# A change to a kernel

A Trainium2 kernel in Tile. Each change is traced through the code before it is run; then its result is given, and at the end why.

## The inputs

From the reference program:

~~~python
kernel_name = 'mk_xattn_seq_d2_seqx_r4_999e5a'
~~~

The reference program's inputs, by name, type and shape:

~~~text
x: float32 [1, 2048, 256]
ctx_768: float32 [1, 1601, 192]
L0_xattn_W_proj: float32 [192, 256]
L0_xattn_b_proj: float32 [256]
L0_xattn_g_state: float32 [256]
L0_xattn_beta_state: float32 [256]
L0_xattn_g_input: float32 [256]
L0_xattn_beta_input: float32 [256]
L0_xattn_g_out: float32 [256]
L0_xattn_beta_out: float32 [256]
L0_xattn_W_u: float32 [512, 256]
L0_xattn_b_u: float32 [256]
L0_xattn_W_r: float32 [512, 256]
L0_xattn_b_r: float32 [256]
L0_xattn_W_n: float32 [512, 256]
L0_xattn_b_n: float32 [256]
L1_xattn_ln1_g: float32 [256]
L1_xattn_ln1_b: float32 [256]
L1_xattn_ln2_g: float32 [256]
L1_xattn_ln2_b: float32 [256]
L1_xattn_ln3_g: float32 [256]
L1_xattn_ln3_b: float32 [256]
L1_xattn_sa_wq: float32 [256, 256]
L1_xattn_sa_bq: float32 [256]
L1_xattn_sa_wk: float32 [256, 256]
L1_xattn_sa_bk: float32 [256]
L1_xattn_sa_wv: float32 [256, 256]
L1_xattn_sa_bv: float32 [256]
L1_xattn_sa_wo: float32 [256, 256]
L1_xattn_sa_bo: float32 [256]
L1_xattn_ca_wq: float32 [256, 256]
L1_xattn_ca_bq: float32 [256]
L1_xattn_ca_wk: float32 [256, 192]
L1_xattn_ca_bk: float32 [256]
L1_xattn_ca_wv: float32 [256, 192]
L1_xattn_ca_bv: float32 [256]
L1_xattn_ca_wo: float32 [256, 256]
L1_xattn_ca_bo: float32 [256]
L1_xattn_mlp_w1: float32 [1024, 256]
L1_xattn_mlp_b1: float32 [1024]
L1_xattn_mlp_w2: float32 [256, 1024]
L1_xattn_mlp_b2: float32 [256]
~~~

## The kernel

This version passes the check below.

~~~python
from contextlib import ExitStack
import concourse.bass as bass
import concourse.tile as tile
from concourse import mybir
from concourse._compat import with_exitstack
from concourse.masks import make_identity
F32 = mybir.dt.float32
AF = mybir.ActivationFunctionType
ALU = mybir.AluOpType
AX = mybir.AxisListType
PSUM = bass.MemoryType.PSUM
P = 128
S = 2048
D = 256
L = 1601
C = 192
CK = 96
HEADS = 16
HD = 16
HP = 32
G = 4
DP = HEADS * HP
FF = 1024
NT = S // P
QB = 512
NQB = S // QB
EPS = 1e-5
_COLS = {}
_n = 0
for _name, _w in (
    ("b_proj", 2), ("g_state", 2), ("beta_state", 2), ("g_input", 2), ("beta_input", 2), ("b_r", 2),
    ("ln1_g", 2), ("ln1_b", 2), ("ln2_g", 2), ("ln2_b", 2), ("ln3_g", 2), ("ln3_b", 2),
    ("sa_bq", 4), ("sa_bk", 4), ("ca_bq", 4), ("ca_bk", 4), ("mlp_b1", 8),
):
    _COLS[_name] = (_n, _w)
    _n += _w
NCOLS = _n
_ROWS = {}
_n = 0
for _name, _w in (
    ("b_proj", D), ("b_u", D), ("b_n", D), ("g_out", D), ("beta_out", D),
    ("sa_bv", DP), ("sa_bo", D), ("ca_bv", DP), ("ca_bo", D), ("mlp_b2", D),
):
    _ROWS[_name] = (_n, _w)
    _n += _w
NROWS = _n
def chunks(n, step):
    return [(i, min(step, n - i)) for i in range(0, n, step)]
def even_blocks(n, parts):
    out, at = [], 0
    for i in range(parts):
        w = n // parts + (i < n % parts)
        out.append((at, w))
        at += w
    return out
@with_exitstack
def xattn_kernel(
    ctx: ExitStack,
    tc: tile.TileContext,
    x, xT, ctxT, cols, rows,
    w_proj, w_u, w_r, w_n,
    sa_wq, sa_wk, sa_wv, sa_wo,
    ca_wq, ca_wk, ca_wv, ca_wo,
    mlp_w1, mlp_w2,
    out,
):
    nc = tc.nc
    const = ctx.enter_context(tc.tile_pool(name="const", bufs=1))
    small = ctx.enter_context(tc.tile_pool(name="small", bufs=2))
    w_prep = tc.alloc_tile_pool(name="w_prep", bufs=1, side="right")
    p0 = tc.alloc_tile_pool(name="p0", bufs=1, side="right")
    l0 = ExitStack()
    pa = l0.enter_context(tc.tile_pool(name="pa", bufs=1, side="right"))
    ctx_sb = pa.tile([CK, 2, L], F32, name="ctx_sb")
    w_proj_sb = pa.tile([CK, 2, D], F32, name="w_proj_sb")
    nc.sync.dma_start(w_proj_sb, w_proj.rearrange("(c p) n -> p c n", p=CK))
    for n0, nw in even_blocks(L, 4):
        nc.sync.dma_start(
            ctx_sb[:, :, n0 : n0 + nw],
            ctxT.rearrange("(c p) n -> p c n", p=CK)[:, :, n0 : n0 + nw],
        )
    cols_sb = const.tile([P, NCOLS], F32, name="cols_sb")
    nc.scalar.dma_start(cols_sb, cols)
    first_rows = _ROWS["sa_bv"][0]
    rows_sb = const.tile([P, NROWS - first_rows], F32, name="rows_sb")
    rows_of = {False: (rows_sb, first_rows)}
    ident = const.tile([P, P], F32, name="ident")
    make_identity(nc, ident)
    res = const.tile([P, NT, D], F32, name="res")
    def col(name, i):
        at, _ = _COLS[name]
        return cols_sb[:, at + i : at + i + 1]
    def row(name, p=P):
        at, w = _ROWS[name]
        t, base = rows_of[at < first_rows]
        return t[:p, at - base : at - base + w]
    def load_weights(pool, w, p, name, queue=nc.gpsimd):
        k, n = w.shape
        t = pool.tile([p, k // p, n], F32, name=name)
        queue.dma_start(t, w.rearrange("(c p) n -> p c n", p=p))
        return t
    def load_compact(pool, w, p, name, queue=nc.gpsimd):
        k, n = w.shape
        stage = w_prep.tile([p, k // p, n], F32, name="stage")
        queue.dma_start(stage, w.rearrange("(c p) n -> p c n", p=p))
        t = pool.tile([p, k // p, D], F32, name=name)
        for c in range(k // p):
            nc.gpsimd.tensor_copy(
                t[:, c, :].rearrange("p (h w) -> p h w", w=HD),
                stage[:, c, :].rearrange("p (h w) -> p h w", w=HP)[:, :, :HD],
            )
        return t
    def norm_stats(mv, src, t):
        st = small.tile([P, 6], F32, name="bn_st", bufs=4)
        nc.vector.bn_stats(st, src)
        nc.vector.bn_aggr(mv[:, t, :], st)
    def inverse_root(var, name, n=4, bufs=2, keep=None):
        keep = keep or kept
        v, y, a = (small.tile([P, n], F32, name=f"{name}_{x}", bufs=bufs) for x in "vya")
        i32 = mybir.dt.int32
        keep(nc.vector.tensor_scalar_add(v, var, EPS))
        keep(
            nc.vector.tensor_scalar(
                y.bitcast(i32), v.bitcast(i32), -0.5, float(0x5F3759DF), ALU.mult, ALU.add
            )
        )
        for _ in range(3):
            keep(nc.gpsimd.tensor_mul(a, y, y))
            keep(nc.gpsimd.tensor_mul(a, a, v))
            keep(nc.gpsimd.tensor_scalar(a, a, -0.5, 1.5, ALU.mult, ALU.add))
            keep(nc.gpsimd.tensor_mul(y, y, a))
        return y
    LC = chunks(L, P)
    l0_rows = p0.tile([P, first_rows], F32, name="l0_rows")
    rows_of[True] = (l0_rows, 0)
    routed = p0.tile([P, NT, D], F32, name="routed")
    mv_r = p0.tile([P, NT, 2], F32, name="mv_r")
    mv_x = p0.tile([P, NT, 2], F32, name="mv_x")
    pw = l0.enter_context(tc.tile_pool(name="pw", bufs=2, side="right"))
    xT_sb = pa.tile([P, 2, S], F32, name="xT_sb")
    tokT = pa.tile([P, 2, L], F32, name="tokT")
    tok = pa.tile([P, len(LC), D], F32, name="tok")
    for c in range(2):
        nc.sync.dma_start(xT_sb[:, c, :], xT[c * P : (c + 1) * P, :])
    nc.sync.dma_start(l0_rows, rows[:first_rows].partition_broadcast(P))
    for t4 in range(4):
        nc.sync.dma_start(
            res[:, t4 * 4 : (t4 + 1) * 4, :],
            x[t4 * QB : (t4 + 1) * QB, :].rearrange("(t p) d -> p t d", p=P),
        )
    w_u_sb = load_weights(p0, w_u, P, "w_u_sb", nc.sync)
    w_r_sb = load_weights(p0, w_r, P, "w_r_sb", nc.sync)
    w_n_sb = load_weights(p0, w_n, P, "w_n_sb", nc.sync)
    nc.sync.dma_start(rows_sb, rows[first_rows:].partition_broadcast(P))
    sa_wk_sb = load_compact(w_prep, sa_wk, P, "sa_wk_sb", nc.sync)
    sa_wv_sb = load_compact(w_prep, sa_wv, P, "sa_wv_sb", nc.sync)
    ca_wk_sb = load_compact(w_prep, ca_wk, CK, "ca_wk_sb", nc.sync)
    ca_wv_sb = load_compact(w_prep, ca_wv, CK, "ca_wv_sb", nc.sync)
    ps_s = l0.enter_context(tc.tile_pool(name="ps_s", bufs=1, space=PSUM))
    ps = tc.alloc_tile_pool(name="ps_tok", bufs=4, space=PSUM)
    warm = pa.tile([P, QB], F32, name="warm")
    nc.vector.memset(warm, 0.0)
    pt = ps.tile([P, QB], F32, name="tok_ps")
    for _ in range(3):
        nc.tensor.matmul(pt, warm[:, :P], warm, start=True, stop=True)
    for n0, nw in even_blocks(L, 4):
        for m in range(2):
            pt = ps.tile([P, QB], F32, name="tok_ps")
            for c in range(2):
                nc.tensor.matmul(
                    pt[:, :nw],
                    w_proj_sb[:, c, m * P : (m + 1) * P],
                    ctx_sb[:, c, n0 : n0 + nw],
                    start=(c == 0),
                    stop=(c == 1),
                )
            nc.scalar.activation(
                tokT[:, m, n0 : n0 + nw], pt[:, :nw], AF.Identity, bias=col("b_proj", m)
            )
    def l0_scores(t):
        sc = ps_s.tile([P, 4 * QB], F32, name="l0_sc")
        for n0, nw in chunks(L, QB):
            for c in range(2):
                nc.tensor.matmul(
                    sc[:, n0 : n0 + nw],
                    xT_sb[:, c, t * P : (t + 1) * P],
                    tokT[:, c, n0 : n0 + nw],
                    start=(c == 0),
                    stop=(c == 1),
                )
        nmx = small.tile([P, 1], F32, name="l0_nmx")
        nc.vector.tensor_reduce(nmx, sc[:, :L], AX.X, ALU.max, negate=True)
        nc.vector.tensor_scalar_mul(nmx, nmx, 1.0 / 16.0)
        pr = pw.tile([P, L], F32, name="l0_p")
        den = small.tile([P, 1], F32, name="l0_den")
        nc.scalar.activation(
            pr, sc[:, :L], AF.Exp, bias=nmx, scale=1.0 / 16.0, accum_out=den
        )
        rden = small.tile([P, 1], F32, name="l0_rden")
        nc.vector.reciprocal(rden, den)
        return pr, rden
    got = l0_scores(0)
    for i, (k0, kw) in enumerate(LC):
        pt = ps.tile([P, QB], F32, name="tok_ps")
        for c in range(2):
            nc.tensor.matmul(
                pt[:kw, :D],
                ctx_sb[:, c, k0 : k0 + kw],
                w_proj_sb[:, c, :],
                start=(c == 0),
                stop=(c == 1),
            )
        nc.vector.tensor_add(tok[:kw, i, :], pt[:kw, :D], row("b_proj", kw))
    ps.release()
    ps_t = l0.enter_context(tc.tile_pool(name="ps_t", bufs=3, space=PSUM))
    ps_r = l0.enter_context(tc.tile_pool(name="ps_r", bufs=1, space=PSUM))
    def l0_values(t, pr, rden):
        pT = pw.tile([P, len(LC), P], F32, name="l0_pT")
        for c0, cw in chunks(len(LC), 4):
            tp = ps_t.tile([P, 4, P], F32, name="l0_tp")
            for i in range(cw):
                k0, kw = LC[c0 + i]
                nc.tensor.transpose(tp[:kw, i, :], pr[:, k0 : k0 + kw], ident)
            full = [i for i in range(cw) if LC[c0 + i][1] == P]
            if full:
                if c0 >= 8:
                    nc.vector.tensor_copy(pT[:, c0 : c0 + len(full), :], tp[:, : len(full), :])
                else:
                    nc.scalar.copy(pT[:, c0 : c0 + len(full), :], tp[:, : len(full), :])
            for i in range(len(full), cw):
                kw = LC[c0 + i][1]
                nc.vector.tensor_copy(pT[:kw, c0 + i, :], tp[:kw, i, :])
        rp = ps_r.tile([P, D], F32, name="l0_rp")
        for i, (k0, kw) in enumerate(LC):
            nc.tensor.matmul(
                rp,
                pT[:kw, i, :],
                tok[:kw, i, :],
                start=(i == 0),
                stop=(i == len(LC) - 1),
            )
        nc.vector.tensor_scalar_mul(routed[:, t, :], rp, rden)
        norm_stats(mv_r, routed[:, t, :], t)
        norm_stats(mv_x, res[:, t, :], t)
    pend = (0, *got)
    for t in range(1, NT):
        got = l0_scores(t)
        l0_values(*pend)
        pend = (t, *got)
    l0_values(*pend)
    l0.close()
    def kept(ins):
        tc.keep_in_program_order(ins)
        return ins
    def mm(out_, lhsT, rhs, **kw):
        kept(nc.tensor.matmul(out_, lhsT, rhs, **kw))
    def transpose(out_, in_):
        kept(nc.tensor.transpose(out_, in_, ident))
    KCS = {"sa": chunks(S, P), "ca": chunks(L, P)}
    WV = HD + 1
    VW = HEADS * WV + HP - WV
    def heads(ap, w):
        return ap.rearrange("p (h w) -> p h w", w=w)
    def load_wo(pool, w, name):
        t = pool.tile([P, G // 2, D], F32, name=name)
        v = w.rearrange("(pr hf j w) n -> hf j w pr n", hf=2, j=4, w=HP)
        for hf in range(2):
            for j in range(4):
                r = j * HP + hf * HD
                nc.gpsimd.dma_start(t[r : r + HD, :, :], v[hf, j, :HD])
        return t
    ps_row = ctx.enter_context(tc.tile_pool(name="ps_row", bufs=7, space=PSUM))
    ps_av = ctx.enter_context(tc.tile_pool(name="ps_av", bufs=1, space=PSUM))
    def bank():
        return ps_row.tile([P, QB], F32, name="bank")
    sa_pool = tc.alloc_tile_pool(name="sa_pool", bufs=1)
    hT_sa = sa_pool.tile([P, 2, S], F32, name="hT_sa")
    k_sa = sa_pool.tile([P, G, S], F32, name="k_sa")
    v_sa = sa_pool.tile([P, len(KCS["sa"]), VW], F32, name="v_sa")
    kt, vt, wqs, wos = {"sa": k_sa}, {"sa": v_sa}, {}, {}
    wqs["sa"] = load_compact(sa_pool, sa_wq, P, "sa_wq_sb")
    wos["sa"] = load_wo(sa_pool, sa_wo, "sa_wo_sb")
    bias8 = sa_pool.tile([P, 4 * G - 1], F32, name="bias8")
    b0 = _COLS["sa_bq"][0]
    for hf in range(2):
        for j in range(4):
            r = (hf * 4 + j) * HD
            nc.sync.dma_start(
                bias8[r : r + HD, :], cols[j * HP : j * HP + HD, b0 + hf : b0 + hf + 4 * G - 1]
            )
    def bias_of(name, pr):
        at = _COLS[name][0] - b0 + 2 * pr
        return bias8[:, at : at + 1]
    def spread(queue, dst, src, hf):
        for j in range(4):
            r = (hf * 4 + j) * HD
            queue.dma_start(dst[j * HP : j * HP + HD], src[r : r + HD])
    one = sa_pool.tile([P, 1], F32, name="one")
    nc.gpsimd.memset(one, 1.0)
    nc.gpsimd.memset(v_sa, 1.0)
    lead = tc.alloc_tile_pool(name="lead", bufs=1)
    shs, qa_bufs = [], []
    for i in range(2):
        sh = lead.tile([P, HP], F32, name=f"sh{i}")
        nc.gpsimd.memset(sh, 0.0)
        shs.append(sh)
    for i in range(3):
        qa = lead.tile([P, QB], F32, name=f"qa{i}")
        nc.gpsimd.memset(qa, 0.0)
        qa_bufs.append(qa)
    zero = lead.tile([4, QB], F32, name="zero")
    nc.gpsimd.memset(zero, 0.0)
    ITEMS = [
        (pre, qb, g)
        for pre, qb in (
            ("sa", 0), ("sa", 1), ("ca", 0), ("sa", 2), ("ca", 1), ("sa", 3), ("ca", 2), ("ca", 3),
        )
        for g in range(G)
    ]
    START = []
    for pre, _, _ in ITEMS:
        START.append(START[-1][0] + START[-1][1] if START else 0)
        START[-1] = (START[-1], len(KCS[pre]))
    NU = START[-1][0] + START[-1][1]
    groups = [(n, i) for n in range(len(ITEMS)) for i in range(START[n][1])]
    AHEAD = START[0][1] + 4
    ORDER = (
        "m0 s21 s22 m3 m3 s11 s00 a0h m1 s02 s03 m0 m3 s01 s12 a0h s10 s32 m1 s13 s30 m2 m1 a1 "
        "s20 m2 s23 m1 m0 m2 m3 a2 s31 s33 m2 m0 a3"
    ).split()
    FURTHER = (0, 1, 2, 0)
    qas, q8s, mxps, oTs, hTs = {}, {}, {}, {}, {"sa": {}, "ca": {}}
    at = {}
    def later(u, step):
        at.setdefault(min(u, NU), []).append(step)
    def q_project(n):
        pre, qb, g = ITEMS[n]
        if g % 2 == 0:
            src = hT_sa[:, :, qb * QB : (qb + 1) * QB] if pre == "sa" else hTs["ca"][qb]
            pq = bank()
            for c in range(2):
                mm(
                    pq,
                    wqs[pre][:, c, g // 2 * P : (g // 2 + 1) * P],
                    src[:, c, :],
                    start=(c == 0),
                    stop=(c == 1),
                )
            q8s[n // 2] = lead.tile([P, QB], F32, name="q8")
            kept(
                nc.scalar.activation(
                    q8s[n // 2], pq, AF.Identity, bias=bias_of(f"{pre}_bq", g // 2)
                )
            )
        qas[n] = qa_bufs[n % 3]
        mxps[n] = lead.tile([P, 4, 4, 4], F32, name="mxp", bufs=3)
        spread(nc.sync, qas[n], q8s[n // 2], g % 2)
        nc.sync.dma_start(qas[n].rearrange("(j w) n -> w j n", w=HP)[HD], zero)
    def mx_block(n, i, j):
        pre, qb, g = ITEMS[n]
        r = slice(j * HP, (j + 1) * HP)
        full = len(KCS[pre]) // 4
        mx = bank()
        if i < 4 * full:
            kb, qt = divmod(i, 4)
            mm(
                mx,
                qas[n][r, qt * P : (qt + 1) * P],
                kt[pre][r, g, kb * QB : (kb + 1) * QB],
                start=True,
                stop=True,
            )
            kept(nc.vector.tensor_reduce(mxps[n][:, j, qt, kb : kb + 1], mx, AX.X, ALU.max))
        else:
            left = L - full * QB
            for qt in range(4):
                mm(
                    mx[:, qt * left : (qt + 1) * left],
                    qas[n][r, qt * P : (qt + 1) * P],
                    kt[pre][r, g, full * QB :],
                    start=True,
                    stop=True,
                    skip_group_check=True,
                )
            kept(
                nc.vector.tensor_reduce(
                    mxps[n][:, j, :, full],
                    mx[:, : 4 * left].rearrange("p (t k) -> p t k", t=4),
                    AX.X,
                    ALU.max,
                )
            )
    def mx_finish(n):
        sh = shs[n % 2]
        kept(
            nc.vector.tensor_reduce(
                sh[:, :16].rearrange("p (j t) -> p j t", j=4), mxps[n], AX.X, ALU.max, negate=True
            )
        )
        shT = lead.tile([P, HP], F32, name="shT", bufs=2)
        kept(nc.vector.transpose(shT, sh))
        d = tc.dram_tile([P, HP], F32, name=f"sh_dram{n}")
        nc.sync.dma_start(d, shT)
        nc.sync.dma_start(
            qas[n].rearrange("(j w) (t a x) -> w j t a x", w=HP, t=4, x=HP)[HD],
            d.rearrange("(a i j t) x -> i j t a x", a=4, i=2, j=4)[0],
        )
    def scores(u, j):
        n, ci = groups[u]
        pre, qb, g = ITEMS[n]
        k0, kw = KCS[pre][ci]
        r = slice(j * HP, (j + 1) * HP)
        sc = bank()
        mm(sc[:kw], kt[pre][r, g, k0 : k0 + kw], qas[n][r, :], start=True, stop=True)
        pt = work.tile([P, QB], F32, name=f"pt{u % 4}", bufs=4)
        kept(nc.scalar.activation(pt[:kw], sc[:kw], AF.Exp, scale=HD**-0.5))
        pts[u, j] = pt
    avs, pts, ons = {}, {}, {}
    def values(u, halves=(0, 1)):
        n, ci = groups[u]
        pre, qb, g = ITEMS[n]
        kw = KCS[pre][ci][1]
        if ci == 0 and 0 in halves:
            avs[n] = ps_av.tile([P, QB], F32, name="av")
        q = slice(halves[0] * QB // 2, (halves[-1] + 1) * QB // 2)
        for j in range(4):
            h = g * 4 + j
            mm(
                avs[n][j * HP : (j + 1) * HP, q],
                vt[pre][:kw, ci, h * WV : h * WV + HP],
                pts[u, j][:kw, q],
                start=(ci == 0 and 0 in halves),
                stop=(ci == len(KCS[pre]) - 1),
                skip_group_check=True,
            )
        if 1 in halves:
            for j in range(4):
                del pts[u, j]
            if ci == len(KCS[pre]) - 1:
                item_end(n)
            if u + 1 < NU:
                for step in at.pop(u + 1, []):
                    step()
    def item_end(n):
        pre, qb, g = ITEMS[n]
        if g == 0:
            oTs[pre, qb] = work.tile([P, G // 2, QB], F32, name="oT", bufs=1)
        avT = work.tile([P, QB // HP, HP], F32, name="avT", bufs=1)
        kept(nc.vector.transpose(avT.rearrange("p b w -> p (b w)"), avs[n]))
        rs = work.tile([P, QB // HP], F32, name="rs16")
        kept(nc.vector.reciprocal(rs, avT[:, :, HD]))
        if g % 2 == 0:
            ons[n // 2] = work.tile([P, QB // HP, 2, HD], F32, name="on")
        on = ons[n // 2]
        kept(
            nc.gpsimd.tensor_mul(
                on[:, :, g % 2, :],
                avT[:, :, :HD],
                rs.unsqueeze(2).to_broadcast([P, QB // HP, HD]),
            )
        )
        def back():
            kept(
                nc.vector.transpose(
                    oTs[pre, qb][:, g // 2, :], on.rearrange("p b h w -> p (b h w)")
                )
            )
        u = START[n][0] + START[n][1]
        if g % 2:
            later(u + 2, back)
        if g == G - 1:
            for i, step in enumerate(o_project_steps(pre, qb)):
                later(u + 4 + i, step)
            if pre == "sa":
                steps = norm_steps("ca", qb, "ln2", "ca_bo")
            else:
                steps = norm_steps("mlp", qb, "ln3", "mlp_b2")
            for i, step in enumerate(steps):
                later(u + 6 + i, step)
    def o_project_steps(pre, qb):
        oT = oTs[pre, qb]
        def step(t2):
            po = bank().rearrange("p (i d) -> p i d", i=2)
            for i in range(2):
                t = 2 * t2 + i
                for c in range(G // 2):
                    mm(
                        po[:, i, :],
                        oT[:, c, t * P : (t + 1) * P],
                        wos[pre][:, c, :],
                        start=(c == 0),
                        stop=(c == G // 2 - 1),
                    )
            r = res[:, qb * 4 + 2 * t2 : qb * 4 + 2 * t2 + 2, :]
            kept(nc.vector.tensor_add(r, po, r))
        return [lambda t2=t2: step(t2) for t2 in range(2)]
    def norm_steps(kind, qb, ln, bias):
        t0 = qb * 4
        xns = []
        got = {}
        def stats(i):
            if i == 0:
                got["mvb"] = work.tile([P, 4, 2], F32, name="mvb")
            st = small.tile([P, 6], F32, name="bn_st", bufs=4)
            kept(nc.vector.bn_stats(st, res[:, t0 + i, :]))
            kept(nc.vector.bn_aggr(got["mvb"][:, i, :], st))
        def root():
            got["rs"] = inverse_root(got["mvb"][:, :, 1], "nr")
        def normed(i):
            xn = work.tile([P, D], F32, name="xn", bufs=4)
            kept(
                nc.vector.tensor_scalar(
                    xn, res[:, t0 + i, :], got["mvb"][:, i, 0:1], got["rs"][:, i : i + 1],
                    ALU.subtract, ALU.mult,
                )
            )
            xns.append(xn)
            kept(nc.gpsimd.tensor_add(res[:, t0 + i, :], res[:, t0 + i, :], row(bias)))
        def turn(c):
            if c == 0 and kind == "mlp":
                hTs.setdefault(kind, {})[qb] = hT_sa[:, :, qb * QB : (qb + 1) * QB]
            elif c == 0:
                hTs.setdefault(kind, {})[qb] = work.tile([P, 2, QB], F32, name="hT", bufs=2)
            pt = bank()
            for i in range(4):
                transpose(pt[:, i * P : (i + 1) * P], xns[i][:, c * P : (c + 1) * P])
            kept(
                nc.scalar.activation(
                    hTs[kind][qb][:, c, :], pt, AF.Identity,
                    bias=col(f"{ln}_b", c), scale=col(f"{ln}_g", c),
                )
            )
        nothing = lambda: None
        return [
            *(lambda i=i: stats(i) for i in range(4)),
            root,
            nothing,
            *(lambda i=i: normed(i) for i in range(4)),
            *(lambda c=c: turn(c) for c in range(2)),
        ]
    taken = [0] * 4
    def ahead(j):
        k = taken[j]
        if k == NU:
            return
        n, i = groups[k]
        mx_block(n, i, j)
        taken[j] += 1
        if min(taken) > k and i == START[n][1] - 1:
            mx_finish(n)
    def lead_unit():
        for j in (2, 3, 0, 1):
            ahead(j)
    pb = tc.alloc_tile_pool(name="pb", bufs=2, side="right")
    def deviation(var, name):
        rs = small.tile([P, 4], F32, name=name)
        kept(nc.vector.tensor_scalar_add(rs, var, EPS))
        kept(nc.scalar.activation(rs, rs, AF.Sqrt))
        return rs
    def inverse(rs):
        kept(nc.vector.reciprocal(rs, rs))
        return rs
    def stats_of(mvb, i, src):
        st = small.tile([P, 6], F32, name="bn_st", bufs=4)
        kept(nc.vector.bn_stats(st, src))
        kept(nc.vector.bn_aggr(mvb[:, i, :], st))
    def shift_of(mean, rs, name):
        ms = small.tile([P, 4], F32, name=name)
        kept(nc.vector.scalar_tensor_tensor(ms, mean, -1.0, rs, ALU.mult, ALU.mult))
        return ms
    def turn_block(xns, dst, g, b, both=False):
        for c in range(2):
            pt = bank()
            for i in range(4):
                transpose(pt[:, i * P : (i + 1) * P], xns[i][:, c * P : (c + 1) * P])
            if c == 0 or not both:
                kept(
                    nc.scalar.activation(
                        dst[:, c, :], pt, AF.Identity, bias=col(b, c), scale=col(g, c)
                    )
                )
            else:
                kept(
                    nc.vector.tensor_scalar(
                        dst[:, c, :], pt, col(g, c), col(b, c), ALU.mult, ALU.add
                    )
                )
    xns, nTs, rps, us, cands, mvs, devs, hns = ({} for _ in range(8))
    def normed_in(b):
        ts = slice(4 * b, 4 * b + 4)
        rx, rr = deviation(mv_x[:, ts, 1], "rs_x"), deviation(mv_r[:, ts, 1], "rs_r")
        inverse(rx)
        sr = shift_of(mv_r[:, ts, 0], inverse(rr), "ms_r")
        xns[b] = []
        for i, t in enumerate(range(4 * b, 4 * b + 4)):
            xn = pb.tile([P, D], F32, name="xn", bufs=5)
            kept(
                nc.vector.tensor_scalar(
                    xn, res[:, t, :], mv_x[:, t, 0:1], rx[:, i : i + 1], ALU.subtract, ALU.mult
                )
            )
            xns[b].append(xn)
        for i, t in enumerate(range(4 * b, 4 * b + 4)):
            r = routed[:, t, :]
            kept(
                nc.scalar.activation(
                    r, r, AF.Identity, bias=sr[:, i : i + 1], scale=rr[:, i : i + 1]
                )
            )
            xns[b].append(r)
    def turned_in(b):
        nTs[b] = [pb.tile([P, 2, QB], F32, name=nm) for nm in ("ps_nT", "in_nT")]
        turn_block(xns[b][:4], nTs[b][0], "g_state", "beta_state", both=True)
        turn_block(xns[b][4:], nTs[b][1], "g_input", "beta_input", both=True)
    def reset(b):
        rps[b] = pb.tile([P, 2, QB], F32, name="rp_T", bufs=1)
        for m in range(2):
            pr = bank()
            for c in range(4):
                mm(
                    pr,
                    w_r_sb[:, c, m * P : (m + 1) * P],
                    nTs[b][c // 2][:, c % 2, :],
                    start=(c == 0),
                    stop=(c == 3),
                )
            r = pb.tile([P, QB], F32, name="r_sb")
            kept(nc.scalar.activation(r, pr, AF.Sigmoid, bias=col("b_r", m)))
            kept(nc.vector.tensor_mul(rps[b][:, m, :], r, nTs[b][0][:, m, :]))
    def gate(b, first, w, bias, func, name):
        outs = []
        for t2 in range(2):
            pg = bank().rearrange("p (i d) -> p i d", i=2)
            for i in range(2):
                t = 2 * t2 + i
                for c in range(4):
                    src = first if c < 2 else nTs[b][1]
                    mm(
                        pg[:, i, :],
                        src[:, c % 2, t * P : (t + 1) * P],
                        w[:, c, :],
                        start=(c == 0),
                        stop=(c == 3),
                    )
            o = pb.tile([P, 2, D], F32, name=name, bufs=3)
            kept(nc.vector.tensor_add(o, pg, row(bias).unsqueeze(1).to_broadcast([P, 2, D])))
            kept(nc.scalar.activation(o, o, func))
            outs.append(o)
        return outs
    def update(b):
        us[b] = gate(b, nTs[b][0], w_u_sb, "b_u", AF.Sigmoid, "u_sb")
    def candidate(b):
        cands[b] = gate(b, rps[b], w_n_sb, "b_n", AF.Tanh, "cand_sb")
    def blend(b):
        mvs[b] = small.tile([P, 4, 2], F32, name="mv_o")
        for t2 in range(2):
            xs = res[:, 4 * b + 2 * t2 : 4 * b + 2 * t2 + 2, :]
            cand = cands[b][t2]
            kept(nc.vector.tensor_sub(cand, cand, xs))
            kept(nc.vector.tensor_mul(cand, cand, us[b][t2]))
            kept(nc.vector.tensor_add(xs, xs, cand))
            for i in range(2):
                stats_of(mvs[b], 2 * t2 + i, xs[:, i, :])
        devs[b] = deviation(mvs[b][:, :, 1], "rs_o")
    def normed_out(b):
        rs = inverse(devs[b])
        for i in range(4):
            r = res[:, 4 * b + i, :]
            kept(
                nc.vector.scalar_tensor_tensor(
                    r, r, mvs[b][:, i, 0:1], row("g_out"), ALU.subtract, ALU.mult
                )
            )
            kept(
                nc.vector.scalar_tensor_tensor(
                    r, r, rs[:, i : i + 1], row("beta_out"), ALU.mult, ALU.add
                )
            )
        mvs[b] = small.tile([P, 4, 2], F32, name="mv_sa")
        for i in range(4):
            stats_of(mvs[b], i, res[:, 4 * b + i, :])
    def begin_sa(b):
        devs[b] = deviation(mvs[b][:, :, 1], "rs_sa")
    def normed_sa(b):
        rs = inverse(devs[b])
        ms = shift_of(mvs[b][:, :, 0], rs, "ms_sa")
        hns[b] = []
        for i in range(4):
            r = res[:, 4 * b + i, :]
            hn = pb.tile([P, D], F32, name="hn", bufs=8)
            kept(
                nc.scalar.activation(
                    hn, r, AF.Identity, bias=ms[:, i : i + 1], scale=rs[:, i : i + 1]
                )
            )
            hns[b].append(hn)
            kept(nc.gpsimd.tensor_add(r, r, row("sa_bo")))
    def turned_sa(b):
        turn_block(hns[b], hT_sa[:, :, b * QB : (b + 1) * QB], "ln1_g", "ln1_b")
    def k_block(pre, w, src, pr, n0, nw, k8):
        pk = bank()
        for c in range(2):
            mm(
                pk[:, :nw],
                w[:, c, pr * P : (pr + 1) * P],
                src[:, c, n0 : n0 + nw],
                start=(c == 0),
                stop=(c == 1),
            )
        kept(nc.scalar.activation(k8, pk[:, :nw], AF.Identity, bias=bias_of(f"{pre}_bk", pr)))
    def v_block(pre, w, src, ci):
        k0, kw = KCS[pre][ci]
        pv = bank()
        for c in range(2):
            mm(
                pv[:kw, :D],
                src[:, c, k0 : k0 + kw],
                w[:, c, :],
                start=(c == 0),
                stop=(c == 1),
            )
        kept(
            nc.vector.tensor_add(
                heads(vt[pre][:kw, ci, : HEADS * WV], WV)[:, :, :HD],
                heads(pv[:kw, :D], HD),
                heads(row(f"{pre}_bv", kw), HP)[:, :, :HD],
            )
        )
    def k_sa_block(b):
        for pr in range(G // 2):
            k8 = pb.tile([P, QB], F32, name="k8", bufs=3)
            k_block("sa", sa_wk_sb, hT_sa, pr, b * QB, QB, k8)
            for hf in range(2):
                spread(nc.sync, k_sa[:, 2 * pr + hf, b * QB : (b + 1) * QB], k8, hf)
    def v_sa_block(b):
        for ci in range(4 * b, 4 * b + 4):
            v_block("sa", sa_wv_sb, hT_sa, ci)
    for g in range(G):
        kept(nc.scalar.copy(k_sa[:, g, :], one.to_broadcast([P, S])))
    normed_in(0)
    turned_in(0)
    reset(0)
    normed_in(1)
    update(0)
    turned_in(1)
    for b in range(2):
        candidate(b)
        blend(b)
        reset(b + 1)
        normed_out(b)
        normed_in(b + 2)
        update(b + 1)
        begin_sa(b)
        turned_in(b + 2)
        normed_sa(b)
        if b > 0:
            turned_sa(b - 1)
    candidate(2)
    k_sa_block(0)
    blend(2)
    v_sa_block(0)
    reset(3)
    normed_out(2)
    q_project(0)
    update(3)
    begin_sa(2)
    turned_sa(1)
    normed_sa(2)
    candidate(3)
    k_sa_block(1)
    blend(3)
    lead_unit()
    v_sa_block(1)
    turned_sa(2)
    lead_unit()
    normed_out(3)
    begin_sa(3)
    lead_unit()
    k_sa_block(2)
    lead_unit()
    normed_sa(3)
    v_sa_block(2)
    for _ in range(5):
        lead_unit()
    turned_sa(3)
    lead_unit()
    k_sa_block(3)
    q_project(1)
    lead_unit()
    v_sa_block(3)
    lead_unit()
    pb.release()
    p0.release()
    kv_ca = tc.alloc_tile_pool(name="kv_ca", bufs=1)
    k_ca = kv_ca.tile([P, G, L], F32, name="k_ca")
    v_ca = kv_ca.tile([P, len(KCS["ca"]), VW], F32, name="v_ca")
    wqs["ca"] = load_compact(kv_ca, ca_wq, P, "ca_wq_sb")
    wos["ca"] = load_wo(kv_ca, ca_wo, "ca_wo_sb")
    kt["ca"], vt["ca"] = k_ca, v_ca
    nc.gpsimd.memset(v_ca, 1.0)
    pc = tc.alloc_tile_pool(name="pc", bufs=1, side="right")
    ctx2_sb = pc.tile([CK, 2, L], F32, name="ctx2_sb")
    for c in range(2):
        nc.sync.dma_start(ctx2_sb[:, c, :], ctxT[c * CK : (c + 1) * CK, :])
    k8s = [pc.tile([P, L], F32, name=f"k8_{pr}") for pr in range(G // 2)]
    for g in range(G):
        kept(nc.scalar.copy(k_ca[:, g, :], one.to_broadcast([P, L])))
    def k_ca_block(pr, n0, nw):
        k_block("ca", ca_wk_sb, ctx2_sb, pr, n0, nw, k8s[pr][:, n0 : n0 + nw])
        if n0 + nw == L:
            for hf in range(2):
                spread(nc.scalar, k_ca[:, 2 * pr + hf, :], k8s[pr], hf)
    pieces = [
        lambda pr=pr, n0=n0, nw=nw: k_ca_block(pr, n0, nw)
        for pr in range(G // 2)
        for n0, nw in even_blocks(L, 4)
    ] + [
        lambda ci=ci: v_block("ca", ca_wv_sb, ctx2_sb, ci) for ci in range(len(KCS["ca"]))
    ]
    for n in range(2, len(ITEMS)):
        later(START[n][0] - AHEAD - 4, lambda n=n: q_project(n))
    left = AHEAD - taken[0]
    for k in range(left):
        lead_unit()
        for step in pieces[k * len(pieces) // left : (k + 1) * len(pieces) // left]:
            step()
    for j in range(4):
        for _ in range(FURTHER[j]):
            ahead(j)
    pc.release()
    w_prep.release()
    assert taken == [AHEAD + f for f in FURTHER]
    work = ctx.enter_context(tc.tile_pool(name="work", bufs=2, side="right"))
    assert (NU - AHEAD) % 4 == 0
    for u in range(0, NU - AHEAD, 4):
        half = 0
        for w in ORDER:
            if w[0] == "s":
                scores(u + int(w[1]), int(w[2]))
            elif w[0] == "m":
                ahead(int(w[1]))
            else:
                v = u + int(w[1]) - 1
                if w.endswith("h"):
                    part, half = (half,), 1 - half
                else:
                    part = (0, 1)
                if v >= 0:
                    values(v, part)
    for u in range(NU - AHEAD, NU):
        for j in range(4):
            scores(u, j)
        values(u - 1)
    values(NU - 1)
    ends = at.pop(NU)
    assert not at
    kv_ca.release()
    w_mlp = tc.alloc_tile_pool(name="w_mlp", bufs=2)
    w1_sb = k_sa[:, 0, :].rearrange("p (c n) -> p c n", c=2)
    w2_sb = k_sa[:, 1, :].rearrange("p (c n) -> p c n", c=FF // P)
    hid_bufs = [
        k_sa[:, 2:4, :].rearrange("p g s -> p (g s)").rearrange("p (f n) -> p f n", n=QB),
        v_sa.rearrange("p c w -> p (c w)")[:, : FF // P * QB].rearrange("p (f n) -> p f n", n=QB),
    ]
    nc.gpsimd.dma_start(w1_sb, mlp_w1.rearrange("(c p) n -> p c n", p=P))
    nc.gpsimd.dma_start(w2_sb, mlp_w2.rearrange("(c p) n -> p c n", p=P))
    hids = {}
    def hidden(qb):
        hT = hTs["mlp"][qb]
        hids[qb] = hid_bufs[qb % 2]
        for f in range(FF // P):
            ph = bank()
            for c in range(2):
                mm(
                    ph,
                    w1_sb[:, c, f * P : (f + 1) * P],
                    hT[:, c, :],
                    start=(c == 0),
                    stop=(c == 1),
                )
            kept(nc.scalar.activation(hids[qb][:, f, :], ph, AF.Gelu, bias=col("mlp_b1", f)))
    def outputs(qb):
        o = w_mlp.tile([P, 4, D], F32, name="o")
        dst = out[qb * QB : (qb + 1) * QB, :].rearrange("(t p) d -> p t d", p=P)
        for i2 in range(2):
            po = bank().rearrange("p (i d) -> p i d", i=2)
            for i in range(2):
                t = 2 * i2 + i
                for f in range(FF // P):
                    mm(
                        po[:, i, :],
                        hids[qb][:, f, t * P : (t + 1) * P],
                        w2_sb[:, f, :],
                        start=(f == 0),
                        stop=(f == FF // P - 1),
                    )
            t0 = qb * 4 + 2 * i2
            two = slice(2 * i2, 2 * i2 + 2)
            kept(nc.vector.tensor_add(o[:, two, :], po, res[:, t0 : t0 + 2, :]))
            nc.sync.dma_start(dst[:, two, :], o[:, two, :])
    transposed, projected, stats, turned = ends[0], ends[1:3], ends[3:8], ends[8:]
    hidden(0)
    transposed()
    outputs(0)
    for step in projected:
        step()
    hidden(1)
    for step in stats:
        step()
    outputs(1)
    for step in turned:
        step()
    for qb in range(2, NQB):
        hidden(qb)
        outputs(qb)
    w_mlp.release()
    lead.release()
    sa_pool.release()
def kernel(**inputs):
    import numpy as np
    import concourse.bacc as bacc
    from concourse.bass_utils import run_bass_kernel_spmd
    a = {k: np.asarray(v) for k, v in inputs.items()}
    l0 = {k[len("L0_xattn_"):]: v for k, v in a.items() if k.startswith("L0_xattn_")}
    l1 = {k[len("L1_xattn_"):]: v for k, v in a.items() if k.startswith("L1_xattn_")}
    def padded(w, one=None):
        o = np.zeros((*w.shape[:-1], HEADS, HP), w.dtype)
        o[..., :HD] = w.reshape(*w.shape[:-1], HEADS, HD)
        if one is not None:
            o[..., HD] = one
        return o.reshape(*w.shape[:-1], DP)
    vec = {
        "b_proj": l0["b_proj"], "g_state": l0["g_state"], "beta_state": l0["beta_state"],
        "g_input": l0["g_input"], "beta_input": l0["beta_input"], "b_r": l0["b_r"],
        "b_u": l0["b_u"], "b_n": l0["b_n"], "g_out": l0["g_out"], "beta_out": l0["beta_out"],
        "mlp_b1": l1["mlp_b1"], "mlp_b2": l1["mlp_b2"],
    }
    for k in ("ln1_g", "ln1_b", "ln2_g", "ln2_b", "ln3_g", "ln3_b"):
        vec[k] = l1[k]
    for pre in ("sa", "ca"):
        vec[f"{pre}_bq"] = padded(l1[f"{pre}_bq"])
        vec[f"{pre}_bk"] = padded(l1[f"{pre}_bk"], 1.0)
        vec[f"{pre}_bv"] = padded(l1[f"{pre}_bv"], 1.0)
        vec[f"{pre}_bo"] = l1[f"{pre}_bo"]
    arrays = {
        "x": a["x"][0],
        "xT": a["x"][0].T,
        "ctxT": a["ctx_768"][0].T,
        "cols": np.concatenate([vec[k].reshape(w, P) for k, (_, w) in _COLS.items()], 0).T,
        "rows": np.concatenate([vec[k] for k in _ROWS], 0),
        "w_proj": l0["W_proj"], "w_u": l0["W_u"], "w_r": l0["W_r"], "w_n": l0["W_n"],
    }
    for pre in ("sa", "ca"):
        for k in ("wq", "wk", "wv"):
            arrays[f"{pre}_{k}"] = padded(l1[f"{pre}_{k}"].T)
        arrays[f"{pre}_wo"] = padded(l1[f"{pre}_wo"]).T
    arrays["mlp_w1"] = l1["mlp_w1"].T
    arrays["mlp_w2"] = l1["mlp_w2"].T
    nc = bacc.Bacc("TRN2", target_bir_lowering=False, num_devices=1)
    arrays = {f"in_{k}_dram": np.ascontiguousarray(v) for k, v in arrays.items()}
    args = [
        nc.dram_tensor(k, v.shape, mybir.dt.from_np(v.dtype), kind="ExternalInput").ap()
        for k, v in arrays.items()
    ]
    args.append(nc.dram_tensor("out_0_dram", (S, D), F32, kind="ExternalOutput").ap())
    with tile.TileContext(nc) as tc:
        xattn_kernel(tc, *args)
    r = run_bass_kernel_spmd(nc, [arrays], core_ids=[0])
    return r.results[0]["out_0_dram"].reshape(1, S, D)
~~~

## The check

Each version is built for the chip and then run in the instruction-level simulator with its race detector on. The run must end, and the outputs must be finite and agree with the reference within bounds. A version can fail by a data race, a semaphore race, a deadlock, NaN or inf, wrong values, a read of memory that it has not written, or a refusal by the build. The simulator fills memory that was never written with NaN and refuses most reads of bytes that still belong to an earlier tile. Tile gives a tile its slot at its first write; tiles of one tag take their slots in the order in which the code first writes them, while other ready work may be reordered; a deadlock over slots is found when the kernel is built. The race detector takes semaphore waits and drains, with what follows from them, as order. Queue order serves between TensorE's matmuls and transposes, except in the row-tile case below; on another engine it does not order a compute instruction's write after an earlier compute instruction's read, whatever the distance. It also counts as data races, when nothing orders them, two engines on one PSUM bank and 32-partition quadrant, reads included; two matmuls from different row tiles of one tiling mode into one bank and quadrant; and two Pool instructions in which different Q7 cores both read or both write the same 16 partitions, the cores being counted from each operand's start partition. A wait on an engine's compute instruction covers its earlier compute instructions. Most reads of SBUF or PSUM bytes last written under another tensor's name are refused, padding included.

## Change 1, to the kernel above

~~~diff
--- before.py
+++ after.py
@@ -57,8 +57,8 @@
 def xattn_kernel(
     ctx: ExitStack,
     tc: tile.TileContext,
-    x, xT, ctxT, cols, rows,
-    w_proj, w_u, w_r, w_n,
+    x, xT, ctx_in, ctxT, cols, rows,
+    w_proj, w_projT, w_u, w_r, w_n,
     sa_wq, sa_wk, sa_wv, sa_wo,
     ca_wq, ca_wk, ca_wv, ca_wo,
     mlp_w1, mlp_w2,
@@ -71,14 +71,18 @@
     p0 = tc.alloc_tile_pool(name="p0", bufs=1, side="right")
     l0 = ExitStack()
     pa = l0.enter_context(tc.tile_pool(name="pa", bufs=1, side="right"))
-    ctx_sb = pa.tile([CK, 2, L], F32, name="ctx_sb")
-    w_proj_sb = pa.tile([CK, 2, D], F32, name="w_proj_sb")
-    nc.sync.dma_start(w_proj_sb, w_proj.rearrange("(c p) n -> p c n", p=CK))
-    for n0, nw in even_blocks(L, 4):
-        nc.sync.dma_start(
-            ctx_sb[:, :, n0 : n0 + nw],
-            ctxT.rearrange("(c p) n -> p c n", p=CK)[:, :, n0 : n0 + nw],
-        )
+    wT_sb = pa.tile([P, 2, D], F32, name="wT_sb")
+    nc.sync.dma_start(wT_sb, w_projT.rearrange("(c p) n -> p c n", p=P))
+    xT_sb = pa.tile([P, 2, S], F32, name="xT_sb")
+    def load_xT(b):
+        at_b = slice(b * QB, (b + 1) * QB)
+        nc.sync.dma_start(xT_sb[:, :, at_b], xT.rearrange("(c p) n -> p c n", p=P)[:, :, at_b])
+    load_xT(0)
+    ctxA = pa.tile([P, L], F32, name="ctxA")
+    nc.sync.dma_start(ctxA, ctxT[:P])
+    ctxB = pa.tile([P, L], F32, name="ctxB")
+    for r in (0, C - P):
+        nc.sync.dma_start(ctxB[r : r + C - P], ctxT[P:])
     cols_sb = const.tile([P, NCOLS], F32, name="cols_sb")
     nc.scalar.dma_start(cols_sb, cols)
     first_rows = _ROWS["sa_bv"][0]
@@ -137,17 +141,27 @@
     mv_r = p0.tile([P, NT, 2], F32, name="mv_r")
     mv_x = p0.tile([P, NT, 2], F32, name="mv_x")
     pw = l0.enter_context(tc.tile_pool(name="pw", bufs=2, side="right"))
-    xT_sb = pa.tile([P, 2, S], F32, name="xT_sb")
-    tokT = pa.tile([P, 2, L], F32, name="tokT")
-    tok = pa.tile([P, len(LC), D], F32, name="tok")
-    for c in range(2):
-        nc.sync.dma_start(xT_sb[:, c, :], xT[c * P : (c + 1) * P, :])
-    nc.sync.dma_start(l0_rows, rows[:first_rows].partition_broadcast(P))
-    for t4 in range(4):
+    y_sb = pa.tile([P, 2, S], F32, name="y_sb")
+    ctxn = pa.tile([P, len(LC), C], F32, name="ctxn")
+    w_proj_sb = pa.tile([CK, 2, D], F32, name="w_proj_sb")
+    def load_x(t4):
         nc.sync.dma_start(
             res[:, t4 * 4 : (t4 + 1) * 4, :],
             x[t4 * QB : (t4 + 1) * QB, :].rearrange("(t p) d -> p t d", p=P),
         )
+    nc.sync.dma_start(l0_rows, rows[:first_rows].partition_broadcast(P))
+    load_x(0)
+    load_xT(1)
+    full_rows = L // P * P
+    nc.sync.dma_start(
+        ctxn[:, : L // P, :], ctx_in[:full_rows].rearrange("(i p) n -> p i n", p=P)
+    )
+    nc.sync.dma_start(ctxn[: L - full_rows, L // P, :], ctx_in[full_rows:])
+    nc.sync.dma_start(w_proj_sb, w_proj.rearrange("(c p) n -> p c n", p=CK))
+    load_xT(2)
+    load_xT(3)
+    for t4 in range(1, 4):
+        load_x(t4)
     w_u_sb = load_weights(p0, w_u, P, "w_u_sb", nc.sync)
     w_r_sb = load_weights(p0, w_r, P, "w_r_sb", nc.sync)
     w_n_sb = load_weights(p0, w_n, P, "w_n_sb", nc.sync)
@@ -163,34 +177,53 @@
     pt = ps.tile([P, QB], F32, name="tok_ps")
     for _ in range(3):
         nc.tensor.matmul(pt, warm[:, :P], warm, start=True, stop=True)
-    for n0, nw in even_blocks(L, 4):
+    def queries(b):
         for m in range(2):
             pt = ps.tile([P, QB], F32, name="tok_ps")
             for c in range(2):
                 nc.tensor.matmul(
-                    pt[:, :nw],
-                    w_proj_sb[:, c, m * P : (m + 1) * P],
-                    ctx_sb[:, c, n0 : n0 + nw],
+                    pt,
+                    wT_sb[:, c, m * P : (m + 1) * P],
+                    xT_sb[:, c, b * QB : (b + 1) * QB],
                     start=(c == 0),
                     stop=(c == 1),
                 )
-            nc.scalar.activation(
-                tokT[:, m, n0 : n0 + nw], pt[:, :nw], AF.Identity, bias=col("b_proj", m)
-            )
-    def l0_scores(t):
+            copy = nc.vector.tensor_copy if m else nc.scalar.copy
+            copy(y_sb[:, m, b * QB : (b + 1) * QB], pt)
+    def scores_a(t):
         sc = ps_s.tile([P, 4 * QB], F32, name="l0_sc")
         for n0, nw in chunks(L, QB):
-            for c in range(2):
-                nc.tensor.matmul(
-                    sc[:, n0 : n0 + nw],
-                    xT_sb[:, c, t * P : (t + 1) * P],
-                    tokT[:, c, n0 : n0 + nw],
-                    start=(c == 0),
-                    stop=(c == 1),
-                )
+            nc.tensor.matmul(
+                sc[:, n0 : n0 + nw],
+                y_sb[:, 0, t * P : (t + 1) * P],
+                ctxA[:, n0 : n0 + nw],
+                start=True,
+                stop=False,
+                skip_group_check=True,
+            )
+        return sc
+    def scores_b(t, sc):
+        for n0, nw, hi in (
+            (0, QB, 0), (QB, QB, 1), (2 * QB, QB // 2, 0), (2 * QB + QB // 2, QB // 2, 1),
+            (3 * QB, L - 3 * QB, 1),
+        ):
+            r = slice(hi * (C - P), (hi + 1) * (C - P))
+            nc.tensor.matmul(
+                sc[:, n0 : n0 + nw],
+                y_sb[r, 1, t * P : (t + 1) * P],
+                ctxB[r, n0 : n0 + nw],
+                start=False,
+                stop=True,
+                skip_group_check=True,
+            )
+        xb = pw.tile([P, D], F32, name="l0_xb")
+        nc.vector.tensor_mul(xb, res[:, t, :], row("b_proj"))
+        cb = small.tile([P, 1], F32, name="l0_cb")
+        nc.vector.tensor_reduce(cb, xb, AX.X, ALU.add)
         nmx = small.tile([P, 1], F32, name="l0_nmx")
         nc.vector.tensor_reduce(nmx, sc[:, :L], AX.X, ALU.max, negate=True)
-        nc.vector.tensor_scalar_mul(nmx, nmx, 1.0 / 16.0)
+        nc.vector.tensor_sub(nmx, nmx, cb)
+        nc.vector.tensor_scalar(nmx, nmx, cb, 1.0 / 16.0, ALU.add, ALU.mult)
         pr = pw.tile([P, L], F32, name="l0_p")
         den = small.tile([P, 1], F32, name="l0_den")
         nc.scalar.activation(
@@ -199,18 +232,10 @@
         rden = small.tile([P, 1], F32, name="l0_rden")
         nc.vector.reciprocal(rden, den)
         return pr, rden
-    got = l0_scores(0)
-    for i, (k0, kw) in enumerate(LC):
-        pt = ps.tile([P, QB], F32, name="tok_ps")
-        for c in range(2):
-            nc.tensor.matmul(
-                pt[:kw, :D],
-                ctx_sb[:, c, k0 : k0 + kw],
-                w_proj_sb[:, c, :],
-                start=(c == 0),
-                stop=(c == 1),
-            )
-        nc.vector.tensor_add(tok[:kw, i, :], pt[:kw, :D], row("b_proj", kw))
+    queries(0)
+    got = scores_b(0, scores_a(0))
+    for b in range(1, NQB):
+        queries(b)
     ps.release()
     ps_t = l0.enter_context(tc.tile_pool(name="ps_t", bufs=3, space=PSUM))
     ps_r = l0.enter_context(tc.tile_pool(name="ps_r", bufs=1, space=PSUM))
@@ -230,24 +255,46 @@
             for i in range(len(full), cw):
                 kw = LC[c0 + i][1]
                 nc.vector.tensor_copy(pT[:kw, c0 + i, :], tp[:kw, i, :])
-        rp = ps_r.tile([P, D], F32, name="l0_rp")
+        rp = ps_r.tile([P, QB], F32, name="l0_rp")
         for i, (k0, kw) in enumerate(LC):
             nc.tensor.matmul(
-                rp,
+                rp[:, :C],
                 pT[:kw, i, :],
-                tok[:kw, i, :],
+                ctxn[:kw, i, :],
                 start=(i == 0),
                 stop=(i == len(LC) - 1),
             )
-        nc.vector.tensor_scalar_mul(routed[:, t, :], rp, rden)
+        un = pw.tile([P, C], F32, name="l0_un")
+        nc.vector.tensor_scalar_mul(un, rp[:, :C], rden)
+        return t, rp, un
+    def l0_turn(t, rp, un):
+        for c in range(2):
+            nc.tensor.transpose(
+                rp[:CK, D + c * P : D + (c + 1) * P], un[:, c * CK : (c + 1) * CK], ident
+            )
+        uT = pw.tile([CK, 2, P], F32, name="l0_uT")
+        nc.scalar.copy(uT, rp[:CK, D:].rearrange("p (c n) -> p c n", c=2))
+        return t, rp, uT
+    def l0_project(t, rp, uT):
+        for c in range(2):
+            nc.tensor.matmul(
+                rp[:, :D], uT[:, c, :], w_proj_sb[:, c, :], start=(c == 0), stop=(c == 1)
+            )
+        nc.vector.tensor_add(routed[:, t, :], rp[:, :D], row("b_proj"))
         norm_stats(mv_r, routed[:, t, :], t)
         norm_stats(mv_x, res[:, t, :], t)
-    pend = (0, *got)
+    pend, mean = (0, *got), None
     for t in range(1, NT):
-        got = l0_scores(t)
-        l0_values(*pend)
+        sc = scores_a(t)
+        if mean:
+            mean = l0_turn(*mean)
+        got = scores_b(t, sc)
+        if mean:
+            l0_project(*mean)
+        mean = l0_values(*pend)
         pend = (t, *got)
-    l0_values(*pend)
+    l0_project(*l0_turn(*mean))
+    l0_project(*l0_turn(*l0_values(*pend)))
     l0.close()
     def kept(ins):
         tc.keep_in_program_order(ins)
@@ -945,10 +992,13 @@
     arrays = {
         "x": a["x"][0],
         "xT": a["x"][0].T,
+        "ctx": a["ctx_768"][0],
         "ctxT": a["ctx_768"][0].T,
         "cols": np.concatenate([vec[k].reshape(w, P) for k, (_, w) in _COLS.items()], 0).T,
         "rows": np.concatenate([vec[k] for k in _ROWS], 0),
-        "w_proj": l0["W_proj"], "w_u": l0["W_u"], "w_r": l0["W_r"], "w_n": l0["W_n"],
+        "w_proj": l0["W_proj"],
+        "w_projT": np.concatenate([l0["W_proj"].T, l0["W_proj"].T[:, P:]], 1),
+        "w_u": l0["W_u"], "w_r": l0["W_r"], "w_n": l0["W_n"],
     }
     for pre in ("sa", "ca"):
         for k in ("wq", "wk", "wv"):
~~~

### Trace

1. Hunks in order.
- Signature and host arrays: `ctx_in` (1601×192) and `w_projT` (256×256, the last 64 columns of W_proj.T repeated) are added; positions match the `arrays` order.
- Loads: `wT_sb` [128,2,256], `xT_sb` by blocks, `ctxA` [128,1601], `ctxB` [128,1601] with `ctxT[128:]` at partitions 0 and 64.
- `y_sb` [128,2,2048], `ctxn` [128,13,192], `w_proj_sb` replace `tokT`, `tok`.
- `queries` uses tag `tok_ps` (4 banks). `scores_a`/`scores_b` write `l0_sc` (4 banks, bufs=1); new tags `l0_xb`, `l0_cb`.
- `tok` loop removed.
- `l0_rp` becomes [128,512] in `ps_r` (bufs=1); `l0_turn`, `l0_project` reuse it; new tags `l0_un`, `l0_uT`.
- The t loop is repipelined.

2. Values. Scores are x·(ctx·W + b)ᵀ = (x·Wᵀ)·ctxᵀ + x·b. `queries` m=0 gives y rows 0..127; m=1 uses `wT_sb` columns 128..255, which are y rows 128..191 twice, matching both halves of `ctxB`. The term x·b is constant along a row and cancels in softmax; `nmx` becomes (−max − cb + cb)/16. Softmax rows sum to one, so `routed` = (p·ctx)·W + b. The arithmetic agrees up to rounding.

3. Written before read. `scores_b(0)` reads `res[:, 0, :]` and `row("b_proj")`: `load_x(0)` and the `l0_rows` DMA come earlier in the code. `scores_a(4)` reads `y_sb` columns 512..639, written by `queries(1)` before the loop. `ctxn` chunk 12 has kw = 1601 − 1536 = 65 and the DMA writes `ctxn[:65, 12, :]`; the matmul reads `ctxn[:kw, i, :]`, exactly those. `uT` reads `rp[:96, 256:512]`, filled by two transposes of 128 columns each.

4. PSUM space. First phase: `ps_s` 4 + `ps_tok` 4 = 8. After `ps.release()`: 4 + 3 + 1 = 8; `l0_rp` grows from 1 KiB to 2 KiB, still one bank. In SBUF `pa` loses `ctx_sb` 12808, `tokT` 12808, `tok` 13312 = 38928 bytes and gains 2048 + 6404 + 6404 + 16384 + 9984 = 41224; `pw` gains 2×(1024+768+1024) = 5632. Growth is about 8 KB. Live in this phase, roughly: const 24 KiB, `w_prep` 12, `p0` 33, `pa` 61, `pw` 31, about 161 KiB against about 208.

5. Slots: does `rp` with one slot deadlock? t=1: `scores_a(1)`, `scores_b(1)`, `l0_values(0)` takes rp(0). t=2: `scores_a(2)`, `l0_turn(0)`, `scores_b(2)`, `l0_project(0)` ends rp(0), then `l0_values(1)` takes rp(1). After t=15: `l0_project(l0_turn(14))` precedes `l0_values(15)`. Each rp's last access is coded before the next first write. `l0_p` (bufs=2): pr(2) needs pr(0) released by the transposes of `l0_values(0)`, coded in t=1. `l0_rden` likewise has at most two live. `l0_sc`(t) needs the Exp of sc(t−1), which depends on nothing later. No cycle forms.

6. Accumulation bits in `rp`. Values: `start=(i == 0)` clears the bank, the group ends before `un` is read. The transposes write columns 256..511 after. `l0_project` c=0 starts afresh on columns 0..255 after `uT` is copied, since it reads `uT`; c=1 adds. Only one group is open at a time. Row tiles here: K=128, K=65, K=96, all from partition 0. The ScalarE and VectorE accesses to `rp` are chained through `un` and `uT` data dependencies.

7. Accumulation bits in `sc`. `scores_a` starts banks 0..3 with columns 0–511, 512–1023, 1024–1535, 1536–1600, one start per bank. `scores_b` adds with `start=False` on the same columns, where the bits are set. The `l0_turn` transposes between them target the `ps_r` bank, not these. The sums are right if ordered.

8. Row tiles in `scores_b`. With C − P = 64, `r` is 0:64 for hi=0 and 64:128 for hi=1, so K=64 and the row tile follows the operands' start partition. The five matmuls:
- (0, 512, hi 0): bank 0, rows 0–63.
- (512, 512, hi 1): bank 1, rows 64–127.
- (1024, 256, hi 0): bank 2, columns 0–255, rows 0–63.
- (1280, 256, hi 1): bank 2, columns 256–511, rows 64–127.
- (1536, 65, hi 1): bank 3, rows 64–127.
All have M=128, so each writes all four quadrants. The third and fourth write bank 2 of `sc` (column 1024 × 4 bytes = 4096, column 1535 ends at 6144, one 2 KiB bank) from different row tiles of the same 64-row mode, and they are adjacent in the code.

9. Does anything order the third and fourth? They write disjoint columns of `sc`, so no data dependency joins them. Both are TensorE instructions; Tile gives such a same-bank pair queue order only, and the check states that queue order does not serve across row tiles. Their inputs, `y_sb` and `ctxB`, come from copies and DMAs finished earlier, so any wait the fourth carries is on VectorE or a DMA queue, not on the third matmul. `skip_group_check=True` concerns the accumulation group and adds no wait. The Trainium skill, PSUM — Partial Sum Buffer, states that different row tiles may not access one bank at the same time, that software must synchronise them, and that two such writes of one tiling mode into one bank and quadrant raise the collision error at 4 or more fp32 columns per matmul. If the scheduler swaps the two, the pair is still unordered. The pair first occurs in `scores_b(0, scores_a(0))` and again for each t up to 15.

10. The other pairs. First and second, and the second and third, write different banks. Fourth and fifth share a row tile. The `scores_a` matmuls (K=128) against `scores_b` (K=64) are of different tiling modes, outside the counted case. The passing `mm` calls with K=32 in `scores` and `mx_block` each take their own `bank()` per row tile, the arrangement missing at bank 2.

11. Operand legality. `tensor_scalar(nmx, nmx, cb, 1/16, ...)` mixes one fp32 pointer scalar with an immediate, all from partition 0. `tensor_mul(xb, res, row)` has both inputs at partition 0. The transpose of `un[:, 96 columns]` gives [96,128] fp32 in PSUM. The hi=1 operands both start at partition 64, an allowed tile position. Nothing here points to a refusal.

12. Weighing. Values, space, slots and written-before-read close. The one fault is two matmuls from row tiles 0 and 64 into bank 2 of `l0_sc` with no semaphore between them, present on every schedule and met at the first `scores_b`. The forecast is a data race of the PSUM bank kind.

Verdict before the run: it fails with a data race (chance of passing: 8 in 100).

### Result

The version failed with a data race.

~~~text
PsumBankConflict: PSUM bank conflict (core 0): PE WRITE(l0_sc_156) and the earlier PE WRITE(l0_sc_156) both use PSUM bank 2, partitions 0-31, and nothing orders them: the earlier instruction is PE instruction #14 and engine PE is only synchronized with PE instructions through #7. PSUM collision: two Tensor Engine matmuls from different row tiles (stationary operands at SBUF partitions 0 and 64, tiling mode 64x128) write the same PSUM bank quadrant (partitions 0-127 and 0-127) without ordering. The PE array runs different row tiles of one tiling mode concurrently; on trn2 this is NRT error 1004 (PSUM_COLLISION) at 4 or more fp32 columns per matmul and silently wrong sums at 1-2 columns.
Prior Instruction I-163 :  PE Matmult out=[dt.float32@l0_sc_156_set+1024:[[2048, 128], [1, 256]]] in=[dt.float32@ctxB_76_set+1024:[[1601, 64], [1, 256]], dt.float32@y_sb_95_set+2048:[[4096, 64], [1, 128]]] start_tensor_calc=False stop_tensor_calc=True tile_size=(64, 128) tile_position=(0, 0) 
Current Instruction I-164 :  PE Matmult out=[dt.float32@l0_sc_156_set+1280:[[2048, 128], [1, 256]]] in=[dt.float32@ctxB_76_set+103744:[[1601, 64], [1, 256]], dt.float32@y_sb_95_set+264192:[[4096, 64], [1, 128]]] start_tensor_calc=False stop_tensor_calc=True tile_size=(64, 128) tile_position=(64, 0) 
~~~

## Trying a fix

Steps 8 and 9 found this fault: instructions I-163 and I-164 write columns 1024 to 1279 and 1280 to 1535 of `l0_sc`, both in bank 2, from stationary partitions 0 and 64, unordered. One row tile has to write all of bank 2. `ctxB` and `y_sb` hold the same rows in both halves, so either half serves.

~~~diff
--- before.py
+++ after.py
@@ -205,5 +205,5 @@
     def scores_b(t, sc):
         for n0, nw, hi in (
-            (0, QB, 0), (QB, QB, 1), (2 * QB, QB // 2, 0), (2 * QB + QB // 2, QB // 2, 1),
+            (0, QB, 0), (QB, QB, 1), (2 * QB, QB, 0),
             (3 * QB, L - 3 * QB, 1),
         ):
~~~

Four matmuls remain in `scores_b`, one per bank, with row tiles 0, 64, 0, 64, so no bank is written from two of them. The third reads 512 columns of the lower half of `ctxB`, all loaded, and fills exactly one bank whose bits `scores_a` set. No space or slot count changes. The remaining risk is a second fault that the early stop hid, such as in the shared `l0_rp` bank or in rounding; steps 2 and 6 speak against both. Chance of passing: 90 in 100.

The patched version passed the check.

The pass confirms that one row tile per bank in `scores_b` clears the message and that no second fault shows; the patched version was not run on a chip. The patch cures the fault. It gives up the near-even split of columns, 768 against 833, for 1024 against 577. The cause's "`ctxB` and `y_sb` hold the same rows in both halves" holds for `y_sb` only in its plane `y_sb[:, 1]`.

## Why change 1 failed

The rule that decides the case comes from the Trainium skill, PSUM — Partial Sum Buffer: software must keep different row tiles off one bank at the same time. Before the change, `l0_scores` contracted all 128 partitions for each of its matmuls, so a bank of `l0_sc` never met two row tiles. At 256 fp32 columns per matmul, message and skill page both put a chip at error 1004 (not run).

The trace in hindsight. The forecast was right. Step 8 decided it by listing the five `scores_b` matmuls and placing the third and fourth in bank 2; step 9 showed that nothing orders them. Step 9's reading of `skip_group_check=True` as adding no wait rested on builder code that is not printed; the message confirms that no ordering existed. The patched version keeps the K=128 `scores_a` and K=64 `scores_b` writes in one bank, so the simulator accepts what step 10 dismissed.

To carry over. When a change splits a contraction into row tiles whose operands start at different partitions, map each matmul's output to 2 KiB PSUM banks and 32-partition quadrants, and check that no bank and quadrant takes writes from two row tiles of one tiling mode with only queue order between them. Disjoint columns inside one bank do not separate them.
